# A change to a kernel

A Trainium2 kernel in raw Bass. Each change is traced through the code before it is run; then its result is given, and at the end why.

## The inputs

From the reference program:

~~~python
kernel_name = 'mk_lm_tower_d1_tok_ids1024_r4_8096b7'
~~~

The reference program's inputs, by name, type and shape:

~~~text
x: int32 [32, 128]
L0_tok_emb_W: float32 [256, 64]
L0_tok_emb_b: float32 [256]
L0_tok_Wq: float32 [256, 256]
L0_tok_bq: float32 [256]
L0_tok_Wk: float32 [256, 256]
L0_tok_bk: float32 [256]
L0_tok_Wv: float32 [256, 256]
L0_tok_bv: float32 [256]
L0_tok_Wo: float32 [256, 256]
L0_tok_bo: float32 [256]
L0_attn_Wq: float32 [256, 256]
L0_attn_Wk: float32 [256, 256]
L0_attn_Wv: float32 [256, 256]
L0_attn_Wbeta: float32 [256, 16]
L0_attn_Wg: float32 [256, 256]
L0_attn_Wout: float32 [256, 256]
L0_attn_ln_g: float32 [256]
L0_attn_ln_b: float32 [256]
L0_ffn_gate_w: float32 [32, 256]
L0_ffn_gate_b: float32 [32]
L0_ffn_w1: float32 [32, 257, 1024]
L0_ffn_w2: float32 [32, 1025, 256]
~~~

## The kernel

This version passes the check below. Parts that the changes do not touch are left out, as marked.

~~~python
import concourse.bass as bass
from concourse import mybir
from contextlib import ExitStack
F32 = mybir.dt.float32
I32 = mybir.dt.int32
ALU = mybir.AluOpType
ACT = mybir.ActivationFunctionType
AX = mybir.AxisListType
P = 128
B, T = 32, 128
E, C = 256, 64
H, D = 16, 16
X, HID, TOPK = 32, 1024, 8
KT = E // P
PAIRS = B // 2
HP = H // 2
GB = P // H
QB = P // X
QUADS = B // QB
NPROJ = 4 * E + H
HT = HID // P
# ... lines 22 to 24 left out
START = 16
class Chain:
    def __init__(self, eng, sem):
        self.eng, self.sem, self.base, self.k, self.i, self.per, self.first = eng, sem, 0, 0, None, 0, 0
# ... lines 29 to 32 left out
    def link(self, ins):
        self.k += 1
        ins.then_inc(self.sem, 1)
        self.eng.wait_ge(self.sem, self.value())
    def enter(self, i, per, first=0):
        self.base, self.k, self.i, self.per, self.first = self.base + self.k, 0, i, per, first
# ... lines 39 to 41 left out
def tower(nc, a, out):
    with ExitStack() as life:
        sems = {}
        fresh = []
        def sem(name):
            assert name not in sems, name
            sems[name] = life.enter_context(nc.semaphore(name))
            if "chain" not in name:
                fresh.append(sems[name])
            return sems[name]
        def sb(ctx, name, shape, dt=F32, side=None):
            return ctx.enter_context(nc.sbuf_tensor(name, shape, dt, **({"side": side} if side else {})))
        def pb(ctx, name, width):
            return ctx.enter_context(nc.psum_tensor(name, [P, width], F32))
        def start(sp):
            for s in fresh:
                sp.sem_inc(s, START)
            fresh.clear()
        m = {"start": start, "vch": Chain(nc.vector, sem("v_chain")), "pch": Chain(nc.gpsimd, sem("p_chain"))}
        m["rec_out"] = nc.dram_tensor("rec_out", [B, E, T], F32, kind="Internal").ap()
# ... lines 62 to 77 stand in the diff
            token_attention(nc, a, m, sem, lambda n, s, d=F32: sb(front, n, s, d))
        m["tab"] = sb(held, "tab", [P, PAIRS, 4, E])
        for name, shape in (("newton", [P, 4 * H]), ("norm2", [P, 2, 2 * H]), ("rnorm", [P, 2, 2 * H]),
                            ("sq", [P, 2, 2 * H, D]), ("beta", [P, PAIRS, H])):
            m[name] = sb(held, name, shape)
        with ExitStack() as front:
            recurrent_inputs(nc, a, m, sem, lambda n, s, d=F32: sb(front, n, s, d))
        with ExitStack() as mid:
# ... lines 86 to 102 stand in the diff
    nc.vector.tensor_tensor(tmp, six[:, :, 1], six[:, :, 4], ALU.subtract)
    nc.vector.tensor_tensor(mean, six[:, :, 1], six[:, :, 4], ALU.add)
    ch.link(nc.vector.tensor_tensor(var, six[:, :, 2], six[:, :, 5], ALU.add))
    nc.vector.scalar_tensor_tensor(tmp, tmp, 0.25, tmp, ALU.mult, ALU.mult)
    nc.vector.tensor_scalar(mean, mean, 0.5, None, ALU.mult)
    ch.link(nc.vector.tensor_scalar(var, var, 1.0 / E, eps, ALU.mult, ALU.add))
    return nc.vector.tensor_tensor(var, var, tmp, ALU.add)
# ... lines 110 to 112 left out
    for _ in range(3):
# ... lines 114 to 118 left out
def token_attention(nc, a, m, sem, sb):
    ident, onehot, h_tab = m["ident"], m["onehot"], m["h_tab"]
# ... lines 121 to 132 left out
    cnt, stats6, same_half = m["cnt"], m["stats6"], m["same_half"]
# ... lines 134 to 143 left out
    with ExitStack() as ctx:
        ps = [ctx.enter_context(nc.psum_tensor(f"s_ps{i}", [P, 512], F32)) for i in range(8)]
        block = ctx.enter_context(nc.Block())
        ld_w = [sem(f"ld_w{n}") for n in range(4)]
        ld_e, ld_bq, ld_bv, ld_x = (sem(n) for n in ("ld_e", "ld_bq", "ld_bv", "ld_x"))
        id_ok, bq_ok, masks, w_tp, w_cp = (sem(n) for n in ("id_ok", "bq_ok", "masks", "w_tp", "w_cp"))
        emb_ok, q_mm, q_ok, k_ok = (sem(n) for n in ("emb_ok", "q_mm", "q_ok", "k_ok"))
        s_mm, e_tp, c_dg, c_mm, c1_ok, ln_ok = (sem(n) for n in ("s_mm", "e_tp", "c_dg", "c_mm", "c1_ok", "ln_ok"))
        def weights(eng, n):
            w = ("L0_tok_Wq", "L0_tok_Wk", "L0_tok_Wv", "L0_tok_Wo")[n]
            eng.dma_start(w_nat[:, n], a[w].rearrange("(k p) i -> p k i", p=P)).then_inc(ld_w[n], 16)
        @block.sync
        def _(sp):
            for n in range(2):
                weights(sp, n)
            for s in range(2):
                src = a["x"].rearrange("(s r) t -> s (r t)", s=2)[s]
                sp.dma_start(tok[s * C:(s + 1) * C].rearrange("p r t -> p (r t)"), src.partition_broadcast(C))\
                    .then_inc(ld_x, 16)
            for n in range(2, 4):
                weights(sp, n)
        @block.scalar
        def _(act):
# ... lines 167 to 173 left out
            def copy_weights(n):
                act.wait_ge(w_tp, START + n + 1)
                nc.scalar.copy(w_t[:, n], ps[n][:].rearrange("p (k o) -> p k o", k=KT)).then_inc(w_cp, 1)
# ... lines 177 to 199 left out
        def _(pool):
            pch = m["pch"]
            pch.link(nc.gpsimd.memset(ident[:], 0.0))
            nc.gpsimd.affine_select(out=ident[:], in_=ident[:], compare_op=ALU.not_equal, fill=1.0, base=0,
                                    pattern=[[-1, P]], channel_multiplier=1).then_inc(id_ok, 1)
            for s in range(2):
                pch.link(nc.gpsimd.iota(cid[s * C:(s + 1) * C], pattern=[[0, 1]], base=0, channel_multiplier=1,
                                        allow_small_or_imprecise_dtypes=True))
            pch.link(nc.gpsimd.memset(m["mhalf"][:], -0.5))
            for s in range(2):
                pch.link(nc.gpsimd.memset(row_half[s * C:(s + 1) * C, s:s + 1], 1.0))
                pch.link(nc.gpsimd.memset(row_half[s * C:(s + 1) * C, 1 - s:2 - s], 0.0))
            pch.link(nc.gpsimd.memset(col_head[:], 1.0))
            pch.link(nc.gpsimd.affine_select(out=col_head[:], in_=col_head[:], compare_op=ALU.is_ge, fill=0.0,
                                             base=0, pattern=[[-D, GB]], channel_multiplier=1))
            pch.link(nc.gpsimd.affine_select(out=col_head[:], in_=col_head[:], compare_op=ALU.is_ge, fill=0.0,
                                             base=D - 1, pattern=[[D, GB]], channel_multiplier=-1))
            pch.link(nc.gpsimd.memset(same_half[:], 0.0))
            for s in range(2):
                pch.link(nc.gpsimd.memset(same_half[s * C:(s + 1) * C, s * C:(s + 1) * C], 1.0))
            pool.wait_ge(id_ok, START + 1)
            nc.gpsimd.tensor_tensor(ident64[:], ident[:, 0:C], ident[:, C:P], ALU.add).then_inc(masks, 1)
            pch.link(nc.gpsimd.memset(m["sel"][:], 0.0))
            for q in range(4):
                pch.link(nc.gpsimd.tensor_copy(m["sel"][:, q].rearrange("p (h q) -> p h q", q=4)[:, :, q], col_head[:]))
            pool.wait_ge(ld_bq, START + 32)
            nc.gpsimd.tensor_scalar(bq_s[:], bqk[:, 0], float(D) ** -0.5, None, ALU.mult).then_inc(bq_ok, 1)
        @block.vector
        def _(dve):
# ... lines 229 to 239 left out
            nc.vector.tensor_scalar(cnt1[:], cnt[:], 1.0, None, ALU.max).then_inc(c1_ok, 1)
# ... lines 241 to 251 left out
            nc.vector.tensor_tensor(log_diag[:], ident64[:].unsqueeze(1).broadcast_to([P, PAIRS, C]),
                                    cnt1[:].unsqueeze(2).broadcast_to([P, PAIRS, C]), ALU.mult).then_inc(c_dg, 1)
# ... lines 254 to 257 left out
            half = row_half[:].unsqueeze(1)
# ... lines 259 to 262 left out
        def _(pe):
# ... lines 264 to 307 left out
    with ExitStack() as ctx:
        def sbx(n, s):
            return ctx.enter_context(nc.sbuf_tensor(n, s, F32))
# ... lines 311 to 313 left out
        half = [sbx(f"half{i}", [P, H, C // 2]) for i in range(2)]
# ... lines 315 to 320 left out
        ps_t = ctx.enter_context(nc.psum_tensor("ps_t", [P, HP * P], F32))
# ... lines 322 to 324 left out
        block = ctx.enter_context(nc.Block())
# ... lines 326 to 335 left out
        def turns(work, enter=None):
# ... lines 337 to 341 left out
        def run(eng, work, enter=None, leave=None):
# ... lines 343 to 356 left out
        def _(sp):
            m["start"](sp)
            w_all = m["w_all"]
            for n, w in enumerate(("L0_attn_Wq", "L0_attn_Wk", "L0_attn_Wv", "L0_attn_Wg")):
                sp.dma_start(w_all[:, :, n * E:(n + 1) * E], a[w].rearrange("(k p) o -> p k o", p=P)).then_inc(ld_a, 16)
            sp.dma_start(w_all[:, :, 4 * E:], a["L0_attn_Wbeta"].rearrange("(k p) o -> p k o", p=P)).then_inc(ld_a, 16)
        @block.gpsimd
        def _(pool):
            def logits(i, s):
                pool.wait_ge(ex_ok[s], START + i)
                nc.gpsimd.tensor_tensor(logit[s][:], score[:],
                                        logc[:, bass.ds(2 * i + s, 1)].broadcast_to([P, H, C]), ALU.add)\
                    .then_inc(sc_ok[s], 1)
            def partial_sums(i, s):
                p = prob[s][:].rearrange("p (h c) -> p h c", c=C)
                pool.wait_ge(ex_ok[s], START + i + 1)
                pool.wait_ge(rd_ok[s], START + i)
                nc.gpsimd.tensor_tensor(half[s][:], p[:, :, 0:C // 2], p[:, :, C // 2:], ALU.add).then_inc(hf_ok[s], 1)
                if s == 1:
                    return
                pool.wait_ge(hf_ok[s], START + i + 1)
                nc.gpsimd.tensor_tensor(quarter[s][:], half[s][:, :, 0:C // 4], half[s][:, :, C // 4:], ALU.add)\
                    .then_inc(dn_ok[s], 1)
            def work(p0, p1, p2, p3):
                if p0:
                    logits(*p0)
                if p1:
                    partial_sums(*p1)
            run(nc.gpsimd, work)
        @block.vector
        def _(dve):
# ... lines 388 to 409 left out
            def work(p0, p1, p2, p3):
# ... lines 411 to 420 left out
        def _(act):
# ... lines 422 to 442 left out
            def work(p0, p1, p2, p3):
# ... lines 444 to 455 left out
        def _(pe):
# ... lines 457 to 485 left out
            def work(p0, p1, p2, p3):
# ... lines 487 to 499 left out
IB = 4
UT = 2 * IB * T
def recurrent_inputs(nc, a, m, sem, sb):
    ident, h_tab, g_tab = m["ident"], m["h_tab"], m["g_tab"]
    cnt, stats6, same_half, tab = m["cnt"], m["stats6"], m["same_half"], m["tab"]
# ... lines 505 to 515 left out
    with ExitStack() as ctx:
# ... lines 517 to 521 left out
        ps = [ctx.enter_context(nc.psum_tensor(f"st_ps{i}", [P, 512], F32)) for i in range(2)]
# ... lines 523 to 525 left out
        block = ctx.enter_context(nc.Block())
# ... lines 527 to 533 left out
        def _(sp):
            m["start"](sp)
        @block.vector
        def _(dve):
# ... lines 538 to 555 left out
            def rows(i, s):
# ... lines 557 to 596 left out
        def _(act):
# ... lines 598 to 631 left out
        def _(pe):
# ... lines 633 to 678 left out
class Unit:
    def __init__(self, i, n):
        while n >= 2 * UN:
            i, n = i + 1, n - 2 * UN
        while n < 0:
            i, n = i - 1, n + 2 * UN
        self.i, self.n = i, n
        self.u = 2 * UN * i + n
        self.pair, self.s = 2 * i + n // UN, n // UN
        self.v = 4 * i + n // 4
        self.k, self.block = n // 4 % 2, n % 4
        self.first = n % UN == 0
def recurrence(nc, a, m, sem, sb, pb):
    ident, onehot, tab, sel, rec_out = m["ident"], m["onehot"], m["tab"], m["sel"], m["rec_out"]
# ... lines 693 to 706 left out
    with ExitStack() as ctx:
        block = ctx.enter_context(nc.Block())
# ... lines 709 to 711 left out
        o_st = [sem(f"rec_st{k}") for k in range(KT)]
        o_w, o_ld = sem("o_w"), [sem(f"o_ld{i}") for i in range(2)]
        m["o_st"], m["o_w"], m["o_ld"] = o_st, o_w, o_ld
        @block.sync
        def _(sp):
            m["start"](sp)
            dst = rec_out.rearrange("(i b r) (k m j) t -> i r k j m b t", b=2, r=2, k=KT, j=IB)
            def store(i, w):
                v = 4 * i + w
                sp.wait_ge(oe_ok, START + v + 1)
                for ii in range(IB):
                    sp.dma_start(dst[bass.ds(i, 1), w // 2, w % 2, ii].rearrange("o m b t -> (o m) b t"),
                                 osb[w % 2][32 * ii:32 * ii + 32]).then_inc(o_st[w % 2], 16)
            load_output_constants(sp, a, m, o_w)
            for q in range(2):
                for w in range(4):
                    store(q, w)
                for k in range(KT):
                    sp.wait_ge(o_st[k], START + 64 * 2 * (q + 1))
                load_quad(sp, m, q)
            with nc.sync.Fori(2, TURNS - 1) as i:
                for w in range(4):
                    store(i, w)
            for w in range(3):
                store(TURNS - 1, w)
            m["last_store"] = lambda: store(TURNS - 1, 3)
        @block.gpsimd
        def _(pool):
            def readout(i, n):
                x = Unit(i, n)
                pool.wait_ge(sc_ok, START + x.u + 1)
                pool.wait_ge(sm_ok, START + x.u - 1)
                if x.first:
                    pool.wait_ge(q_ok, START + x.pair + 1)
                nc.gpsimd.tensor_tensor(read[n % 2][:], state[n % 4][:].rearrange("p (b i t) -> p b i t", b=2, i=IB),
                                        q_pos[x.s][:, :, x.k].unsqueeze(2).broadcast_to([P, 2, IB, T]), ALU.mult)\
                    .then_inc(rd_ok, 1)
            def late_updates(i, n):
                x = Unit(i, n)
                pool.wait_ge(u_mm, START + x.u - 4)
                k_feat = tab[:, bass.ds(x.pair, 1), 1, x.k * P:(x.k + 1) * P].rearrange("p o c -> p (o c)")
                out, feat = table_views(m, utab, x, 1, 1)
                nc.gpsimd.tensor_tensor(out, feat, k_feat.rearrange("p (h j) -> p h j", j=D).unsqueeze(1)
                                        .broadcast_to([P, D // 2, HB, D]), ALU.mult).then_inc(t_pool, 1)
            def turn(i, last=False):
                for n in range(2 * UN):
                    readout(i, n)
                    if n % 4 == 1 and not (last and n > 2 * UN - 4):
                        late_updates(i, n + 3)
            late_updates(0, 0)
            with nc.gpsimd.Fori(0, TURNS - 1) as i:
                turn(i)
            turn(TURNS - 1, last=True)
        @block.scalar
        def _(act):
# ... lines 767 to 793 left out
            def mirror(i, n):
                x = Unit(i, n)
                act.wait_ge(t_dve, START + 3 * x.v + 1)
                rows = xtab[x.k][:].rearrange("p i (h j) -> p i h j", j=D)
                nc.scalar.copy(rows[:, D // 2:, :, 0:D // 2],
                               rows[:, 0:D // 2, :, D // 2:].rearrange("p j h i -> p i h j")).then_inc(t_act, 1)
# ... lines 800 to 821 left out
        def _(dve):
            ch = m["vch"]
            def tables(i, n, piece):
                x = Unit(i, n)
                which, half = ((0, 0), (1, 0), (0, 1))[piece]
# ... lines 827 to 829 left out
                cols = slice(half * D // 2, D)
# ... lines 831 to 858 left out
        def _(pe):
# ... lines 860 to 865 left out
            def expand(dst, col, stationary, pos):
                last = None
                for b in range(2):
                    rows = slice(b * C, (b + 1) * C)
# ... lines 870 to 904 left out
            def sums(i, n):
# ... lines 906 to 909 left out
                for ii in range(IB):
                    last = nc.tensor.matmul(ps_o[32 * ii:32 * ii + 32, x.k * 256:(x.k + 1) * 256], sel[:, x.block],
                                            read[n % 2][:, :, ii], start=x.block == 0, stop=x.block == IB - 1,
                                            skip_group_check=True)
# ... lines 914 to 938 left out
def table_views(m, dst, x, which, half):
    rows = slice(half * D // 2, (half + 1) * D // 2)
    feat = m["tab"][:, bass.ds(x.pair, 1), 2 + which, x.k * P:(x.k + 1) * P].rearrange("p o (h i) -> p i (o h)", i=D)
    return (dst[x.k][:, rows].rearrange("p i (h j) -> p i h j", j=D),
            feat[:, rows].unsqueeze(3).broadcast_to([P, D // 2, HB, D]))
def load_output_constants(eng, a, m, done):
    eng.dma_start(m["w_out"][:], a["L0_attn_Wout"].rearrange("(k p) o -> p k o", p=P)).then_inc(done, 16)
    for n, w in enumerate(("L0_attn_ln_g", "L0_attn_ln_b")):
        eng.dma_start(m["ln_gb"][:, n], a[w].rearrange("(k p) -> p k", p=P), allow_slow_non_contiguous=True)\
            .then_inc(done, 16)
    eng.dma_start(m["gw"][:], a["L0_ffn_gate_w"]).then_inc(done, 16)
    for j in range(QB):
        eng.dma_start(m["gb"][j * X:(j + 1) * X], a["L0_ffn_gate_b"].unsqueeze(1)).then_inc(done, 16)
# ... lines 952 to 958 stand in the diff
    gw_t = sb("gw_t", [P, KT, X])
    bn = sb("bn_q", [P, 2, QB, 6])
    mv = sb("mv_q", [P, 2, QB, 2])
    ve = sb("ve_q", [P, 2, QB])
# ... lines 963 to 970 stand in the diff
    nmx = sb("nmx", [P, 1])
    den = sb("den", [P, 1])
    rden = sb("rden_q", [P, 1])
    pr = sb("pr", [P, T])
    top8 = sb("top8", [P, TOPK])
    rep = sb("rep", [P, T])
    pm_t = sb("pm_t", [P, P])
    msb = sb("msb", [P, E])
    with ExitStack() as ctx:
        ps_a = ctx.enter_context(nc.psum_tensor("pq_a", [P, QB, E], F32))
        ps_z = ctx.enter_context(nc.psum_tensor("pq_z", [P, KT, QB, T], F32))
        ps_h = ctx.enter_context(nc.psum_tensor("pq_h", [P, 2, 512], F32))
        ps_l = ctx.enter_context(nc.psum_tensor("pq_l", [P, 512], F32))
        ps_m = ctx.enter_context(nc.psum_tensor("pq_m", [P, 512], F32))
        names = ("o_gwt", "o_gwt_ok", "o_at", "o_bn", "o_pow", "o_zn", "o_zt", "o_ev", "o_gt", "o_y", "o_h", "o_hc",
                 "o_bn2", "o_pow2", "o_x", "o_xt", "o_xtok", "o_lg", "o_nm", "o_ex", "o_pm", "o_pt", "o_ptok", "o_mm",
# ... lines 987 to 1025 stand in the diff
                pch.link(nc.gpsimd.tensor_tensor(rs[:, 0], ve[:, 0], mhalf[:, 0:QB], ALU.pow))
                nc.gpsimd.tensor_tensor(shift[:], neg[:], rs[:, 0], ALU.mult).then_inc(o_pow, 1)
            def second_root(q):
                pool.wait_ge(o_bn2, START + q + 1)
                nc.gpsimd.tensor_tensor(rs[:, 1], ve[:, 1], mhalf[:, 0:QB], ALU.pow).then_inc(o_pow2, 1)
            def work(t, live):
                if live(t):
# ... lines 1033 to 1040 stand in the diff
            def copy_sums(q):
                act.wait_ge(o_mm, START + q + 1)
                nc.scalar.copy(msb[:], ps_m[:, 0:E]).then_inc(o_mmc, 1)
            def copy_merged(q):
                act.wait_ge(o_mt, START + q + 1)
                nc.scalar.copy(merged[:, :, :, QB * q:QB * (q + 1)],
# ... lines 1047 to 1063 left out
            def copy_h2(q):
                act.wait_ge(o_h, START + q + 1)
                nc.scalar.copy(h2[:, QB * q:QB * (q + 1)].rearrange("p j e -> p (j e)"),
                               ps_h[:].rearrange("p s n -> p (s n)")).then_inc(o_hc, 1)
            def scale_rows(q):
                act.wait_ge(o_zt, START + q + 1)
                act.wait_ge(o_h, START + max(q - 1, 0))
# ... lines 1071 to 1075 left out
            def work(t, live):
# ... lines 1077 to 1086 left out
                if live(t - 1):
                    exponential(t - 1)
                if live(t + 2):
# ... lines 1090 to 1102 stand in the diff
                ch.link(last)
                for j in range(QB):
                    last = nc.vector.bn_aggr(mv[:, n, j], bn[:, n, j])
                ch.link(last)
            def input_statistics(q):
# ... lines 1108 to 1111 left out
                nc.vector.tensor_scalar(ve[:, 0], mv[:, 0, :, 1], EPS, None, ALU.add).then_inc(o_bn, 1)
            def h2_statistics(q):
                dve.wait_ge(o_hc, START + q + 1)
                statistics(h2[:, QB * q:QB * (q + 1)], 1)
                nc.vector.tensor_scalar(ve[:, 1], mv[:, 1, :, 1], EPS, None, ALU.add).then_inc(o_bn2, 1)
# ... lines 1117 to 1128 left out
            def softmax_input(q):
                dve.wait_ge(o_lg, START + q + 1)
                ch.link(nc.vector.tensor_scalar(lg[:], ps_l[:, 0:T], gb[:, 0:1], None, ALU.add))
                nc.vector.tensor_reduce(nmx[:], lg[:], AX.X, ALU.max, negate=True).then_inc(o_nm, 1)
# ... lines 1133 to 1141 left out
            def work(t, live):
# ... lines 1143 to 1148 left out
                if live(t - 1):
                    pick(t - 1)
                if live(t):
# ... lines 1152 to 1168 stand in the diff
                for j in range(QB):
                    for k in range(KT):
                        last = nc.tensor.transpose(ps_a[:, j, k * P:(k + 1) * P], ao[q % 2][:, j, k], ident[:])
                last.then_inc(o_at, 1)
            def merge(q):
                pe.wait_ge(o_ptok, START + q + 1)
                for j in range(QB):
                    last = nc.tensor.matmul(ps_m[j * X:(j + 1) * X, 0:E], pm_t[:, j * X:(j + 1) * X], x2[q % 2][:, j],
# ... lines 1177 to 1184 left out
            def transpose_x2(q):
                pe.wait_ge(o_x, START + q + 1)
                pe.wait_ge(o_ev, START + min(q + 3, QUADS))
# ... lines 1188 to 1191 left out
            def project(q, half):
                if half == 0:
                    pe.wait_ge(o_y, START + q + 1)
                cols = slice(half * E, (half + 1) * E)
# ... lines 1196 to 1198 left out
                for s in range(2):
                    rows = slice(s * C, (s + 1) * C)
                    last = nc.tensor.matmul(ps_h[:, s, cols], onehot[rows, 2 * q + half], h_tab[rows, 2 * q + half],
                                            start=False, stop=True)
                if half == 1:
                    last.then_inc(o_h, 1)
# ... lines 1205 to 1212 left out
            def gates(q):
                pe.wait_ge(o_hc, START + q)
                for k in range(KT):
                    for pp in range(2):
                        for s in range(2):
                            rows = slice(s * C, (s + 1) * C)
                            at = (2 * k + pp) * T
# ... lines 1220 to 1229 left out
            def transpose_picks(q):
                pe.wait_ge(o_pm, START + q + 1)
                pe.wait_ge(o_mc, START + q)
                nc.tensor.transpose(ps_m[:, 0:P], picked[:, q], ident[:]).then_inc(o_pt, 1)
            def work(t, live):
# ... lines 1235 to 1240 left out
                if live(t - 1):
                    if t == 1:
                        pe.wait_ge(o_gwt_ok, START + 1)
# ... lines 1244 to 1250 left out
                if live(t + 3):
                    transpose_in(t + 3)
                if live(t - 1):
# ... lines 1254 to 1266 stand in the diff
            transpose_sums(QUADS - 3)
            transpose_x2(QUADS - 1)
            transpose_picks(QUADS - 2)
            logits(QUADS - 1)
            merge(QUADS - 2)
            transpose_sums(QUADS - 2)
# ... lines 1273 to 1318 stand in the diff
    GROUPS = X // QB
    with ExitStack() as ctx:
        ps = ctx.enter_context(nc.psum_tensor("ps_e", [P, 8, 512], F32))
        ps_1 = [ps[:, 2 * s:2 * s + 2].rearrange("p n c -> p (n c)") for s in range(2)]
        ps_t = ps[:, 4:6].rearrange("p n (h q) -> p (n h) q", q=P)
        ps_2 = [ps[:, 6 + s] for s in range(2)]
        ps_s = ps[:, 0:4].rearrange("p n (q e) -> p (n q) e", e=E)
        ps_q = [ps[:, 4 * s:4 * s + 4] for s in range(2)]
# ... lines 1327 to 1337 stand in the diff
                eng.dma_start(dst[q, s], h2[:, QB * q + 2 * s:QB * q + 2 * s + 2]).then_inc(f_out[s], 16)
            eng.wait_ge(f_out[s], START + 16 * QUADS)
        @block.scalar
# ... lines 1341 to 1353 stand in the diff
            def store(g):
                act.wait_ge(eo_ok, START + g + 1)
                act.dma_start(exp_out[QB * g:QB * (g + 1)].rearrange("x b e -> (x b) e"),
                              eo[:, g % 2]).then_inc(eo_st[g % 2], 16)
            for g in range(GROUPS):
                hidden(g)
                if 0 < g < GROUPS - 1:
                    store(g - 1)
                if g + 2 < GROUPS:
# ... lines 1363 to 1368 stand in the diff
            store_rows(act, 1)
# ... lines 1370 to 1388 stand in the diff
            ch = m["vch"]
            blocks = ident[:].rearrange("p (x b) -> p x b", b=B)
            nc.vector.memset(at_expert[:], 0.0)
            nc.vector.memset(strip[:], 0.0)
# ... lines 1393 to 1418 stand in the diff
                    nc.vector.tensor_tensor(spread, at_row[:].unsqueeze(2).broadcast_to([P, B, X]),
# ... lines 1420 to 1426 stand in the diff
                nc.vector.tensor_tensor(rows, ps_q[q % 2][:, :, 0:E], rows, ALU.add).then_inc(f_add, 1)
        @block.tensor
        def _(pe):
            def first_layer(g):
# ... lines 1431 to 1444 stand in the diff
                    last = nc.tensor.matmul(ps_1[s][:, cols], sel[s][:].rearrange("x j b -> x (j b)"), b1[:, cols],
                                            start=False, stop=True, skip_group_check=True)
                last.then_inc(h1_mm, 1)
            def transpose_hidden(g):
                pe.wait_ge(gl, START + g + 1)
                pe.wait_ge(htok, START + 2 * g)
                for h in range(2):
                    for n in range(h * HT // 2, (h + 1) * HT // 2):
                        last = nc.tensor.transpose(ps_t[:, n], hg[:].rearrange("q (p n) -> q n p", n=HT)[:, n], ident[:])
                    last.then_inc(ht, 1)
            def second_bias(g):
                pe.wait_ge(eo_ok, START + g - 1)
                nc.tensor.matmul(ps_2[g % 2][:, 0:E], sel[g % 2][:].rearrange("x j b -> x (j b)"), b2[:],
# ... lines 1458 to 1470 stand in the diff
                    at = QUADS - 1 - q
                    for j in range(QB):
                        rows = slice(j * X, (j + 1) * X)
                        last = nc.tensor.matmul(ps_t[rows, q], strip[rows, at:at + X], picked[rows, q],
                                                start=True, stop=True)
                last.then_inc(row_mm, 1)
            def spread_rows():
                pe.wait_ge(row_ok, SPREAD)
                pe.wait_ge(gl, START + GROUPS)
# ... lines 1480 to 1482 left out
                last.then_inc(row_mm, 1)
            def rows_of_last():
                pe.wait_ge(eo_ok, START + GROUPS)
# ... lines 1486 to 1489 left out
                last.then_inc(row_mm, 1)
            def output_stored(q):
                if q > 1:
                    pe.wait_ge(f_add, START + q - 1)
                for j in range(QB):
                    rows = slice(j * X, (j + 1) * X)
                    nc.tensor.matmul(ps_q[q % 2][:, j, 0:E], picked[rows, q], oq[rows, q], start=True, stop=False)
            def output_last(q):
                for j in range(QB):
                    rows = slice(j * X, (j + 1) * X)
# ... lines 1500 to 1517 stand in the diff
            second_layer(GROUPS - 1, 0)
            pe.wait_ge(row_ok, SUMS)
            output_stored(0)
            second_layer(GROUPS - 1, 1)
            rows_of_last()
            pe.wait_ge(row_ok, ROWS)
            output_last(0)
            for q in range(1, QUADS):
# ... lines 1526 to 1546 left out
~~~

## The check

Each version is built for the chip and then run in the instruction-level simulator with its race detector on. The run must end, and the outputs must be finite and agree with the reference within bounds. A version can fail by a data race, a semaphore race, a deadlock, NaN or inf, wrong values, a read of memory that it has not written, or a refusal by the build. The simulator fills memory that was never written with NaN and refuses most reads of bytes that still belong to an earlier tile.

## Change 1, to the kernel above

~~~diff
--- before.py
+++ after.py
@@ -62,16 +62,21 @@
         m["exp_out"] = nc.dram_tensor("exp_out", [X, B, E], F32, kind="Internal").ap()
         m["ident"] = sb(life, "ident", [P, P])
         m["mhalf"] = sb(life, "mhalf", [P, PAIRS])
-        for name, shape in (("w_out", [P, KT, E]), ("ln_gb", [P, 2, KT]), ("gb", [P, 1])):
+        for name, shape in (("ln_gb", [P, 2, KT]), ("gb", [P, 1])):
             m[name] = sb(life, name, shape)
-        tables = life.enter_context(ExitStack())
-        m["h_tab"] = sb(tables, "h_tab", [P, PAIRS, E], side="right")
-        m["g_tab"] = sb(tables, "g_tab", [P, PAIRS, E], side="right")
-        m["onehot"] = sb(tables, "onehot", [P, PAIRS, T], side="right")
-        m["ao"] = [sb(tables, f"ao{i}", [P, QB, KT, T], side="right") for i in range(2)]
-        m["sel"] = sb(tables, "sel", [P, 4, 32], side="right")
-        for name, shape in (("cnt", [P, PAIRS]), ("stats6", [P, PAIRS, 6]), ("same_half", [P, P]), ("gw", [X, E])):
-            m[name] = sb(tables, name, shape, side="right")
+        pair_tab = sb(life, "pair_tab", [P, PAIRS, 2, E], side="right")
+        late = sb(life, "late", [P, QB * HID], side="right")
+        misc = sb(life, "misc", [P, HID], side="right")
+        m["h_tab"], m["g_tab"] = pair_tab[:, :, 0], pair_tab[:, :, 1]
+        m["onehot"] = late[:, 0:PAIRS * T].rearrange("p (r t) -> p r t", t=T)
+        m["ao"] = [late[:, PAIRS * T + i * HID:PAIRS * T + (i + 1) * HID].rearrange("p (j k t) -> p j k t", k=KT, t=T)
+                   for i in range(2)]
+        m["w_out"] = misc[:, 0:KT * E].rearrange("p (k e) -> p k e", k=KT)
+        m["gw"] = misc[0:X, KT * E:KT * E + E]
+        m["sel"] = misc[:, 768:896].rearrange("p (q c) -> p q c", c=32)
+        m["same_half"] = misc[:, 896:1024]
+        for name, shape in (("cnt", [P, PAIRS]), ("stats6", [P, PAIRS, 6])):
+            m[name] = sb(life, name, shape, side="right")
         held = life.enter_context(ExitStack())
         m["w_all"] = sb(held, "w_all", [P, KT, NPROJ])
         with ExitStack() as front:
@@ -86,17 +91,16 @@
             recurrence(nc, a, m, sem, lambda n, s, d=F32: sb(mid, n, s, d), lambda n, w: pb(mid, n, w))
         held.close()
         for name, shape in (("h2", [P, B, E]), ("picked", [P, QUADS, T]), ("merged", [P, KT, X, B]),
-                            ("b1_sb", [X, HID]), ("b2_sb", [X, E])):
+                            ("zy", [P, 3 * HID]), ("early", [P, 5, QB, HID])):
             m[name] = sb(life, name, shape)
-        weights = life.enter_context(ExitStack())
-        m["w1_sb"] = [sb(weights, "w1_sb0", [P, QB, KT, HID])]
-        m["w2_sb"] = [sb(weights, "w2_sb0", [P, QB, HT, E])]
+        rows = pair_tab[:].rearrange("p (s j r) w e -> p s j (r w e)", s=2, j=QB)
+        blocks = [[(0, m["early"][:, n])] for n in range(5)] + [[(0, rows[:, n])] for n in range(2)]
+        blocks += [[(0, late[:].rearrange("p (j n) -> p j n", j=QB))],
+                   [(0, m["zy"][:].rearrange("p (j n) -> p j n", j=QB - 1)), (QB - 1, misc[:].unsqueeze(1))]]
+        m["wt"] = Slots(a, blocks, [sem(f"wt_ld{n}") for n in range(len(blocks))])
+        m["stored"] = pair_tab[:, 0:PAIRS // 2].rearrange("p r w e -> p (r w e)")
         with ExitStack() as mid:
-            def replace_tables():
-                tables.close()
-                m["w1_sb"].append(sb(weights, "w1_sb1", [P, QB, KT, HID], side="right"))
-                m["w2_sb"].append(sb(weights, "w2_sb1", [P, QB, HT, E], side="right"))
-            recurrent_outputs(nc, a, m, sem, lambda n, s, d=F32: sb(mid, n, s, d), replace_tables)
+            recurrent_outputs(nc, a, m, sem, lambda n, s, d=F32: sb(mid, n, s, d))
         with ExitStack() as last:
             experts(nc, a, m, sem, lambda n, s, d=F32: sb(last, n, s, d), out)
 def row_statistics(nc, ch, six, mean, var, tmp, eps):
@@ -952,7 +956,7 @@
 def load_quad(eng, m, i):
     eng.dma_start(m["ao"][i % 2][:].rearrange("p j k t -> p (j k) t"),
                   m["rec_out"][QB * i:QB * (i + 1)].rearrange("b (k p) t -> p (b k) t", p=P)).then_inc(m["o_ld"][i % 2], 16)
-def recurrent_outputs(nc, a, m, sem, sb, replace_tables):
+def recurrent_outputs(nc, a, m, sem, sb):
     ident, onehot, h_tab, g_tab, mhalf, ao = m["ident"], m["onehot"], m["h_tab"], m["g_tab"], m["mhalf"], m["ao"]
     h2, picked, merged = m["h2"], m["picked"], m["merged"]
     w_out, ln_gb, gw, gb = m["w_out"], m["ln_gb"], m["gw"], m["gb"]
@@ -963,8 +967,9 @@
     rs = sb("rs_q", [P, 2, QB])
     neg, shift = sb("neg_q", [P, QB]), sb("shift_q", [P, QB])
     idle = sb("idle", [P, TOPK])
-    z = sb("z_q", [P, QB, E])
-    y_t = [sb(f"y_t{i}", [P, 2, KT, 2, T]) for i in range(2)]
+    z = m["zy"][:, 0:HID].rearrange("p (j e) -> p j e", e=E)
+    y_t = [m["zy"][:, (i + 1) * HID:(i + 2) * HID].rearrange("p (s k q t) -> p s k q t", s=2, k=KT, q=2)
+           for i in range(2)]
     x2 = [sb(f"x2_{i}", [P, QB, E]) for i in range(2)]
     x2_t = sb("x2_t", [P, KT, QB, T])
     lg = sb("lg_q", [P, T])
@@ -987,39 +992,41 @@
                  "o_mmc", "o_mt", "o_mc")
         (o_gwt, o_gwt_ok, o_at, o_bn, o_pow, o_zn, o_zt, o_ev, o_gt, o_y, o_h, o_hc, o_bn2, o_pow2, o_x, o_xt, o_xtok,
          o_lg, o_nm, o_ex, o_pm, o_pt, o_ptok, o_mm, o_mmc, o_mt, o_mc) = (sem(n) for n in names)
-        w1_ld, w2_ld = ([[sem(f"{n}{s}{h}") for h in range(2)] for s in range(2)] for n in ("w1_ld", "w2_ld"))
-        o_ld, o_w, o_st = m["o_ld"], m["o_w"], m["o_st"]
-        wbias = sem("wbias")
-        m["w1_ld"], m["w2_ld"], m["wbias"] = w1_ld, w2_ld, wbias
+        o_ld, o_w, o_st, wt = m["o_ld"], m["o_w"], m["o_st"], m["wt"]
         pch, ch = m["pch"], m["vch"]
-        def each_step(tail, work):
-            for t in range(QUADS - 1, QUADS + 2) if tail else range(-3, QUADS - 1):
+        def each_step(work, end=QUADS + 2):
+            for t in range(-3, end):
                 work(t, lambda q: 0 <= q < QUADS)
-        def sync_program(sp, tail):
+        block = ctx.enter_context(nc.Block())
+        @block.sync
+        def _(sp):
             m["start"](sp)
-            if tail:
-                for h in range(2):
-                    load_w1(sp, a, QB, h, m["w1_sb"][1], w1_ld[1])
-                for h in range(2):
-                    load_w2(sp, a, QB, h, m["w2_sb"][1], w2_ld[1])
-                return
             m["last_store"]()
             for k in range(KT):
                 sp.wait_ge(o_st[k], START + 64 * PAIRS)
             def load(q):
                 sp.wait_ge(o_at, START + q - 1)
                 load_quad(sp, m, q)
-            load(2)
-            load(3)
-            load_bias(sp, a, m, wbias)
-            for h in range(2):
-                load_w1(sp, a, 0, h, m["w1_sb"][0], w1_ld[0])
+            for q in range(2, 4):
+                load(q)
+            for n in range(2):
+                wt.load_all(sp, n)
             load(4)
-            for h in range(2):
-                load_w2(sp, a, 0, h, m["w2_sb"][0], w2_ld[0])
-            for q in range(5, QUADS):
+            for n in range(2, 4):
+                wt.load_all(sp, n)
+            load(5)
+            wt.load_all(sp, 4)
+            for q in range(6, QUADS):
                 load(q)
-        def gpsimd_program(pool, tail):
+            sp.wait_ge(o_h, START + QUADS // 2)
+            wt.load_all(sp, 5)
+            for j in range(QB):
+                sp.wait_ge(o_h, START + QUADS // 2 + j + 1)
+                wt.load(sp, 6, j, j + 1)
+            for n in range(7, len(wt.blocks)):
+                wt.load_all(sp, n)
+        @block.gpsimd
+        def _(pool):
             def first_root(q):
                 pool.wait_ge(o_bn, START + q + 1)
                 pool.wait_ge(o_zn, START + q)
@@ -1033,8 +1040,9 @@
                     second_root(t)
                 if live(t + 3):
                     first_root(t + 3)
-            each_step(tail, work)
-        def scalar_program(act, tail):
+            each_step(work)
+        @block.scalar
+        def _(act):
             def copy_picks(q):
                 act.wait_ge(o_pt, START + q + 1)
                 nc.scalar.copy(pm_t[:], ps_m[:, 0:P]).then_inc(o_ptok, 1)
@@ -1090,13 +1098,13 @@
                     scale_rows(t + 2)
                 if live(t - 1):
                     copy_picks(t - 1)
-            if not tail:
-                nc.scalar.preload_act_table(ACT.Exp)
-                act.wait_ge(o_gwt, START + 1)
-                nc.scalar.copy(gw_t[:], ps_l[:, 0:KT * X].rearrange("p (k x) -> p k x", k=KT)).then_inc(o_gwt_ok, 1)
-                act.wait_ge(o_w, START + 16 * 8)
-            each_step(tail, work)
-        def vector_program(dve, tail):
+            nc.scalar.preload_act_table(ACT.Exp)
+            act.wait_ge(o_gwt, START + 1)
+            nc.scalar.copy(gw_t[:], ps_l[:, 0:KT * X].rearrange("p (k x) -> p k x", k=KT)).then_inc(o_gwt_ok, 1)
+            act.wait_ge(o_w, START + 16 * 8)
+            each_step(work)
+        @block.vector
+        def _(dve):
             def statistics(src, n):
                 for j in range(QB):
                     last = nc.vector.bn_stats(bn[:, n, j], src[:, j])
@@ -1152,17 +1160,16 @@
                     normalise_h2(t)
                 if live(t + 3):
                     input_statistics(t + 3)
-            if not tail:
-                dve.wait_ge(o_w, START + 16 * 8)
-                each_step(tail, work)
-                return
+            dve.wait_ge(o_w, START + 16 * 8)
+            each_step(work, QUADS - 1)
             h2_statistics(QUADS - 1)
             softmax_input(QUADS - 2)
             normalise_h2(QUADS - 1)
             pick(QUADS - 2)
             softmax_input(QUADS - 1)
             pick(QUADS - 1)
-        def tensor_program(pe, tail):
+        @block.tensor
+        def _(pe):
             def transpose_in(q):
                 pe.wait_ge(o_ld[q % 2], START + 16 * (q // 2) + 16)
                 pe.wait_ge(o_zn, START + q)
@@ -1254,13 +1261,11 @@
                     transpose_picks(t - 1)
                 if live(t + 1):
                     project(t + 1, 1)
-            if not tail:
-                pe.wait_ge(o_w, START + 16 * 8)
-                for k in range(KT):
-                    last = nc.tensor.transpose(ps_l[:, k * X:(k + 1) * X], gw[:, k * P:(k + 1) * P], ident[0:X, 0:X])
-                last.then_inc(o_gwt, 1)
-                each_step(tail, work)
-                return
+            pe.wait_ge(o_w, START + 16 * 8)
+            for k in range(KT):
+                last = nc.tensor.transpose(ps_l[:, k * X:(k + 1) * X], gw[:, k * P:(k + 1) * P], ident[0:X, 0:X])
+            last.then_inc(o_gwt, 1)
+            each_step(work, QUADS - 1)
             transpose_x2(QUADS - 2)
             merge(QUADS - 3)
             logits(QUADS - 2)
@@ -1273,46 +1278,51 @@
             transpose_picks(QUADS - 1)
             merge(QUADS - 1)
             transpose_sums(QUADS - 1)
-        for tail in (False, True):
-            if tail:
-                replace_tables()
-            with nc.Block() as block:
-                @block.sync
-                def _(sp):
-                    sync_program(sp, tail)
-                @block.scalar
-                def _(act):
-                    scalar_program(act, tail)
-                @block.gpsimd
-                def _(pool):
-                    gpsimd_program(pool, tail)
-                @block.vector
-                def _(dve):
-                    vector_program(dve, tail)
-                @block.tensor
-                def _(pe):
-                    tensor_program(pe, tail)
-def load_bias(eng, a, m, done):
-    eng.dma_start(m["b1_sb"][:], a["L0_ffn_w1"][:, E]).then_inc(done, 16)
-    eng.dma_start(m["b2_sb"][:], a["L0_ffn_w2"][:, HID]).then_inc(done, 16)
-def load_w1(eng, a, x, h, dst, done):
-    eng.dma_start(dst[:, :, h],
-                  a["L0_ffn_w1"][bass.ds(x, QB), 0:E].rearrange("x (p k) n -> k p x n", k=KT)[h]).then_inc(done[h], 16)
-def load_w2(eng, a, x, h, dst, done):
-    half = slice(h * HT // 2, (h + 1) * HT // 2)
-    eng.dma_start(dst[:, :, half].rearrange("p x n e -> p x (n e)"),
-                  a["L0_ffn_w2"][bass.ds(x, QB), 0:HID].rearrange("x (p h n) e -> h p x (n e)", h=2, n=HT // 2)[h])\
-        .then_inc(done[h], 16)
+def expert_halves():
+    order = [(1, g, h) for g in range(2) for h in range(2)]
+    for g in range(X // QB):
+        order += [(2, g, h) for h in range(2)]
+        if g + 2 < X // QB:
+            order += [(1, g + 2, h) for h in range(2)]
+    return order
+class Slots:
+    def __init__(self, a, blocks, sems):
+        self.a, self.blocks, self.sems = a, blocks, sems
+        self.order = expert_halves()
+        self.at = {key: n for n, key in enumerate(self.order)}
+        self.counts = [START] * len(blocks)
+        self.landed = [[] for _ in self.order]
+    def source(self, n):
+        layer, g, h = self.order[n]
+        if layer == 1:
+            return self.a["L0_ffn_w1"][QB * g:QB * (g + 1), 0:E].rearrange("x (p k) n -> k p x n", k=KT)[h]
+        return self.a["L0_ffn_w2"][QB * g:QB * (g + 1), 0:HID].rearrange("x (p h n) e -> h p x (n e)", h=2, n=HT // 2)[h]
+    def block(self, n, j, cols):
+        j0, ap = next((j0, ap) for j0, ap in reversed(self.blocks[n % len(self.blocks)]) if j0 <= j)
+        return ap[:, j - j0, cols]
+    def load(self, eng, n, j0, j1, cols=slice(0, HID)):
+        s = n % len(self.blocks)
+        first, ap = next((f, ap) for f, ap in reversed(self.blocks[s]) if f <= j0)
+        self.counts[s] += 16
+        self.landed[n].append(self.counts[s])
+        eng.dma_start(ap[:, j0 - first:j1 - first, cols], self.source(n)[:, j0:j1, cols]).then_inc(self.sems[s], 16)
+    def load_all(self, eng, n):
+        starts = [f for f, _ in self.blocks[n % len(self.blocks)]] + [QB]
+        for j0, j1 in zip(starts, starts[1:]):
+            self.load(eng, n, j0, j1)
+    def wait(self, eng, n, part=-1):
+        eng.wait_ge(self.sems[n % len(self.blocks)], self.landed[n][part])
 def experts(nc, a, m, sem, sb, out):
     ident, merged, exp_out, h2, picked = m["ident"], m["merged"], m["exp_out"], m["h2"], m["picked"]
-    w1, w2, b1, b2, w1_ld, w2_ld = m["w1_sb"], m["w2_sb"], m["b1_sb"], m["b2_sb"], m["w1_ld"], m["w2_ld"]
+    wt, stored = m["wt"], m["stored"]
+    b1, b2 = sb("b1_sb", [X, HID]), sb("b2_sb", [X, E])
     sel = [sb(f"sel{s}", [X, QB, B]) for s in range(2)]
     hg = sb("hg", [P, HID])
     h_t = sb("h_t", [P, HT, P])
     eo = sb("eo", [P, 2, E])
-    oq = sb("oq", [P, QUADS, E])
-    last_rows = sb("last_rows", [P, E])
-    last_picks = sb("last_picks", [P, QUADS, T])
+    oq = stored[:, 0:QUADS * E].rearrange("p (q e) -> p q e", e=E)
+    last_picks = stored[:, QUADS * E:QUADS * (E + T)].rearrange("p (q t) -> p q t", t=T)
+    last_rows = stored[:, QUADS * (E + T):QUADS * (E + T) + E]
     strip = sb("strip", [P, QUADS + X])
     at_row, at_expert = sb("at_row", [P, B]), sb("at_expert", [P, X])
     spread = merged[:, 0]
@@ -1327,11 +1337,14 @@
         ps_p = ps[:, 4, 0:E]
         block = ctx.enter_context(nc.Block())
         sel_ok, h1_mm, gl, ht, htok, eo_ok = (sem(n) for n in ("sel_ok", "h1_mm", "gl", "ht", "htok", "eo_ok"))
-        l1, l2, eo_st, f_out = ([sem(f"{n}{s}") for s in range(2)] for n in ("l1_", "l2_", "eo_st", "z_out"))
+        eo_st, f_out = ([sem(f"{n}{s}") for s in range(2)] for n in ("eo_st", "z_out"))
+        wbias, wt_done = sem("wbias"), sem("wt_done")
         row_ok, row_mm, f_ld, f_mm, f_add = (sem(n) for n in ("row_ok", "row_mm", "z_ld", "z_mm", "z_add"))
-        STRIP, PICKS, SPREAD, SUMS, ROWS = range(START + 1, START + 6)
+        STRIP, ZEROS, PICKS, SPREAD, SUMS, ROWS = range(START + 1, START + 7)
         PICKS_MM, SPREAD_MM, ROWS_MM = range(START + 1, START + 4)
         dst = out.rearrange("(s q p) t e -> q s t p e", s=2, p=2)
+        def after(eng, layer, g, h):
+            eng.wait_ge(wt_done, START + wt.at[layer, g, h] + 1)
         def store_rows(eng, s):
             for q in range(QUADS):
                 eng.wait_ge(f_add, START + q + 1)
@@ -1341,13 +1354,15 @@
         def _(act):
             def selections(g):
                 if g > 1:
-                    act.wait_ge(l2[g % 2], START + 2 * (g // 2))
+                    after(act, 2, g - 2, 1)
                 nc.scalar.copy(sel[g % 2][:], ident[0:X, QB * g:QB * (g + 1)].unsqueeze(2)
                                .broadcast_to([X, QB, B])).then_inc(sel_ok, 1)
             def hidden(g):
                 act.wait_ge(h1_mm, START + g + 1)
                 act.wait_ge(ht, START + 2 * g)
                 nc.scalar.activation(hg[:], ps_1[g % 2], ACT.Gelu).then_inc(gl, 1)
+            act.dma_start(b1[:], a["L0_ffn_w1"][:, E]).then_inc(wbias, 16)
+            act.dma_start(b2[:], a["L0_ffn_w2"][:, HID]).then_inc(wbias, 16)
             selections(0)
             selections(1)
             nc.scalar.preload_act_table(ACT.Gelu)
@@ -1363,6 +1378,7 @@
                     selections(g + 2)
             for s in range(2):
                 act.wait_ge(eo_st[s], START + 16 * (GROUPS // 2 - 1))
+            act.wait_ge(row_ok, ZEROS)
             src = exp_out.rearrange("x (q j) e -> j x q e", j=QB)
             for j in range(QB):
                 act.dma_start(oq[j * X:j * X + STORED], src[j, 0:STORED]).then_inc(f_ld, 16)
@@ -1370,19 +1386,13 @@
         @block.sync
         def _(sp):
             m["start"](sp)
-            def first_weights(g):
-                for h in range(2):
-                    sp.wait_ge(l1[g % 2], START + 2 * (g // 2) - 1 + h)
-                    load_w1(sp, a, QB * g, h, w1[g % 2], w1_ld[g % 2])
-            def second_weights(g):
-                for h in range(2):
-                    sp.wait_ge(l2[g % 2], START + 2 * (g // 2) - 1 + h)
-                    load_w2(sp, a, QB * g, h, w2[g % 2], w2_ld[g % 2])
-            first_weights(2)
-            for g in range(2, GROUPS):
-                if g + 1 < GROUPS:
-                    first_weights(g + 1)
-                second_weights(g)
+            for n in range(len(wt.blocks), len(wt.order)):
+                sp.wait_ge(wt_done, START + n - len(wt.blocks) + 1)
+                if n < len(wt.order) - 1:
+                    wt.load_all(sp, n)
+                else:
+                    for part in range(2):
+                        wt.load(sp, n, 0, QB, slice(part * HID // 2, (part + 1) * HID // 2))
             store_rows(sp, 0)
         @block.vector
         def _(dve):
@@ -1393,26 +1403,29 @@
             ch.link(nc.vector.reduce_sum(at_row[:], blocks.rearrange("p x b -> p b x"), AX.X))
             nc.vector.tensor_copy(strip[:].rearrange("p (x q) -> p q x", q=QUADS)[:, QUADS - 1, 0:QB],
                                   at_row[:, X - QB:X]).then_inc(row_ok, 1)
-            nc.vector.memset(oq[:], 0.0)
             ch.link(nc.vector.reduce_sum(at_expert[:, STORED:STORED + QB], blocks, AX.X))
-            dve.wait_ge(row_mm, PICKS_MM)
-            nc.vector.tensor_copy(last_picks[:], ps_t).then_inc(row_ok, 1)
             def hidden(g, h):
                 dve.wait_ge(ht, START + 2 * g + h + 1)
                 half = slice(h * HT // 2, (h + 1) * HT // 2)
                 nc.vector.tensor_copy(h_t[:, half], ps_t[:, half]).then_inc(htok, 1)
             def results(g):
-                dve.wait_ge(l2[g % 2], START + 2 * (g // 2) + 2)
+                after(dve, 2, g, 1)
                 if g > 1:
                     dve.wait_ge(eo_st[g % 2], START + 16 * (g // 2))
                 nc.vector.tensor_copy(eo[:, g % 2], ps_2[g % 2][:, 0:E]).then_inc(eo_ok, 1)
             for g in range(GROUPS):
+                if g == GROUPS - 3:
+                    after(dve, 1, GROUPS - 2, 1)
+                    nc.vector.memset(oq, 0.0).then_inc(row_ok, 1)
+                if g == GROUPS - 2:
+                    dve.wait_ge(row_mm, PICKS_MM)
+                    nc.vector.tensor_copy(last_picks, ps_t).then_inc(row_ok, 1)
                 for h in range(2):
                     hidden(g, h)
                 if g == GROUPS - 1:
                     dve.wait_ge(row_mm, SPREAD_MM)
                     dve.wait_ge(f_ld, START + 16 * QB)
-                    nc.vector.tensor_tensor(oq[:], oq[:], ps_s, ALU.add).then_inc(row_ok, 1)
+                    nc.vector.tensor_tensor(oq, oq, ps_s, ALU.add).then_inc(row_ok, 1)
                 results(g)
                 if g == GROUPS - 2:
                     dve.wait_ge(h1_mm, START + GROUPS)
@@ -1420,7 +1433,7 @@
                                             at_expert[:].unsqueeze(1).broadcast_to([P, B, X]), ALU.mult)\
                         .then_inc(row_ok, 1)
             dve.wait_ge(row_mm, ROWS_MM)
-            nc.vector.tensor_copy(last_rows[:], ps_p).then_inc(row_ok, 1)
+            nc.vector.tensor_copy(last_rows, ps_p).then_inc(row_ok, 1)
             for q in range(QUADS):
                 dve.wait_ge(f_mm, START + q + 1)
                 rows = h2[:, QB * q:QB * (q + 1)]
@@ -1431,14 +1444,17 @@
                 s = g % 2
                 pe.wait_ge(gl, START + g - 1)
                 for k in range(KT):
-                    pe.wait_ge(w1_ld[s][k], START + 16 * (g // 2) + 16)
+                    n_half = wt.at[1, g, k]
+                    wt.wait(pe, n_half)
                     for n in range(2):
                         cols = slice(n * 512, (n + 1) * 512)
                         for j in range(QB):
                             last = nc.tensor.matmul(ps_1[s][j * B:(j + 1) * B, cols], merged[:, k, QB * g + j],
-                                                    w1[s][:, j, k, cols], start=k == 0, stop=False,
+                                                    wt.block(n_half, j, cols), start=k == 0, stop=False,
                                                     skip_group_check=True)
-                    last.then_inc(l1[s], 1)
+                    last.then_inc(wt_done, 1)
+                if g == 0:
+                    pe.wait_ge(wbias, START + 32)
                 pe.wait_ge(sel_ok, START + g + 1)
                 for n in range(2):
                     cols = slice(n * 512, (n + 1) * 512)
@@ -1458,13 +1474,17 @@
                                  start=True, stop=False, skip_group_check=True)
             def second_layer(g, h):
                 s = g % 2
-                pe.wait_ge(w2_ld[s][h], START + 16 * (g // 2) + 16)
+                n_half = wt.at[2, g, h]
+                wt.wait(pe, n_half, 0)
                 pe.wait_ge(htok, START + 2 * g + h + 1)
                 for n in range(h * HT // 2, (h + 1) * HT // 2):
+                    if n % (HT // 2) == HT // 4:
+                        wt.wait(pe, n_half)
                     for j in range(QB):
                         last = nc.tensor.matmul(ps_2[s][j * B:(j + 1) * B, 0:E], h_t[:, n, j * B:(j + 1) * B],
-                                                w2[s][:, j, n], start=False, stop=n == HT - 1, skip_group_check=True)
-                last.then_inc(l2[s], 1)
+                                                wt.block(n_half, j, slice(n % (HT // 2) * E, (n % (HT // 2) + 1) * E)),
+                                                start=False, stop=n == HT - 1, skip_group_check=True)
+                last.then_inc(wt_done, 1)
             def picks_of_last():
                 pe.wait_ge(row_ok, STRIP)
                 for q in range(QUADS):
@@ -1500,18 +1520,19 @@
                     last = nc.tensor.matmul(ps_q[q % 2][:, j, 0:E], last_picks[rows, q], last_rows[rows],
                                             start=False, stop=True)
                 last.then_inc(f_mm, 1)
-            pe.wait_ge(m["wbias"], START + 32)
             first_layer(0)
-            picks_of_last()
             first_layer(1)
-            pe.wait_ge(row_ok, PICKS)
             for g in range(GROUPS - 1):
                 transpose_hidden(g)
                 second_bias(g)
                 for h in range(2):
                     second_layer(g, h)
+                if g == GROUPS - 3:
+                    picks_of_last()
                 if g + 2 < GROUPS:
                     first_layer(g + 2)
+                if g == GROUPS - 3:
+                    pe.wait_ge(row_ok, PICKS)
             transpose_hidden(GROUPS - 1)
             second_bias(GROUPS - 1)
             spread_rows()
~~~

### Trace

1. Hunks in order.
 - tower: h_tab/g_tab become views of `pair_tab` [P,16,2,256]; onehot and ao become views of `late` [P,4096]; w_out, gw, sel and same_half become views of `misc` [P,1024]. All live for the whole kernel.
 - tower after `held.close()`: `zy` [P,3072], `early` [P,5,4,1024], nine weight slots with semaphores wt_ld0..8, and `stored` over the first half of pair_tab.
 - recurrent_outputs: z and y_t become views of zy; the two blocks merge into one; sync loads halves 0 to 8 there.
 - `Slots` and `expert_halves` are new.
 - experts: oq, last_picks and last_rows become views of stored; b1 and b2 load from the scalar queue; `wt_done` replaces l1/l2; ZEROS is added; picks_of_last moves.

2. Layout. PAIRS*T = 16*128 = 2048; ao0 is late 2048:3072 and ao1 is 3072:4096, with QB = 128/32 = 4, HID = QB*KT*T = 1024. misc: w_out 0:512, gw 512:768 on 32 partitions, sel 768:896 (4*32 = 128), same_half 896:1024. No overlap. `m["ao"][i % 2][:]` on a view with three free dims is legal indexing. `gw` is used as `gw[:, k*P:(k+1)*P]`, 32 rows. `m["sel"][:, q]` gives [P,32]. All fit.

3. Space. New persistent bytes per partition: pair_tab 32 KiB, late 16, misc 4, cnt/stats6 under 1 KiB, ident 0.5. After held closes: h2 32 KiB, picked 8*128*4 = 4, merged 2*32*32*4 = 8, zy 12, early 80. Sum 52+0.5+0.5+136 = about 189 KiB. The mid phase of recurrent_outputs adds x2 2*4 = 8, x2_t 4, lg 0.5, pr, rep, pm_t 0.5 each, msb 1, gw_t 0.25, small rest; 189+15.5 = 204.5, plus left-out tiles at lines 952-958 or so. The skill gives about 208 KiB usable, so this needs bytes.
 pair_tab 32768, late 16384, misc 4096, cnt 64, stats6 384, ident 512, mhalf 64, ln_gb 16, gb 4: 54292. h2 32768, picked 4096, merged 8192, zy 12288, early 81920: 139264. Total 193556.
 Mid: gw_t 256, bn 192, mv 64, ve 32, rs 32, neg+shift 32, idle 32, x2 8192, x2_t 4096, lg 512, nmx, den, rden 12, pr 512, top8 32, rep 512, pm_t 512, msb 1024: 16044. Total 209600 bytes against about 208 KiB. It fits by about 3,200, padding aside (about 25 small tiles, at most 32 bytes each, under 800).
 Experts: b1 4096, b2 1024, sel 2*4*32*4 = 1024, hg 4096, h_t 8*128*4 = 4096, eo 2048, strip 160, at_row 128, at_expert 128: 16800. Total 210356, still about 2,500 below, with the left-out lines not shown. Closed as far as printed.

4. Earlier phases: tables formerly held 16+16+8+8+0.5 KiB plus cnt, stats6, same_half and gw; w_out was 2 KiB. Now 52 KiB plus the small ones; about the same. The growth is negligible.

5. Do the mid-phase reuse orders hold? Slots 0-4 are `early`, allocated partly where held (tab) lay. Sync loads them at the start of the outputs block, after the recurrence block's end. The passing code also wrote new tiles there in the next block. But `m["last_store"]()` still reads osb from the recurrence's `mid`, which has closed.
 Could osb be overwritten by early's loads? last_store waits oe_ok and issues four DMAs; then sp waits `o_st[k] >= START+64*PAIRS` for both k, so all stores have landed before load(2) and wt.load. But z, zy, x2 are written by other engines; those begin after o_ld, o_w, and could overlap osb. The old version had the same kind of exposure, with h2 first at that base. The tiles move: the old order after h2, picked, merged was b1, b2, w1 32 KiB, w2 32 KiB, then z. Now zy follows merged at offset 44 KiB, and early precedes x2 and others.
 osb's address: after held is opened, inside mid, above tab (16*4*256*4 = 64 KiB), w_all (2*1040*4 = 8.1 KiB), newton 256 and so on (about 7 KiB). w_all is allocated first in held, tab next. So mid starts about 80 KiB above the base. zy at 44-56 KiB lies inside tab; early at 56-136 KiB covers part of the mid of the recurrence. early is written only by sync DMA after the o_st waits. x2 etc. lie at 136 KiB and up; the recurrence's mid holds state, read, utab, xtab and osb, in left-out lines, so whether osb reaches 136+ is not determined. bn, mv, gw_t written early by vector would be at risk only then. Formerly these tiles sat at base+44+5+64 = 113 KiB and above.

6. Slot views. rows = pair_tab[:] "p (s j r) w e -> p s j (r w e)", s=2, j=4, r=2: r*w*e = 1024. Slot 5 covers pairs 0..7, slot 6 pairs 8..15. Slot 6's part j covers pairs 8+2j, 9+2j. The r w e group is contiguous, so a merge is legal.
 Who reads pair_tab? project(q) reads `h_tab[rows, 2*q+half]`, g_tab likewise in gates(q) or left-out project lines. Quad q uses pairs 2q, 2q+1. Sync waits o_h >= START+4 for slot 5: projects 0..3 finished with pairs 0..7. But is g_tab read by gates(q), which runs later or earlier than project(q)? gates waits `o_hc >= START+q`, that is h2 of quad q-1 copied, so gates(q) precedes y and project(q) (o_gt precedes o_y in the names). project waits o_y >= q+1, which needs gates(q). So by o_h q+1, gates(q) matmuls are complete. g_tab read by gates covered. Slot 6 part j waits o_h >= START+4+j+1, that is project(4+j) done: pairs 8+2j, 9+2j. Right. o_h comes from the last matmul of project; TensorE matmuls complete in order, as the Trainium skill's TensorE page states.

7. Slot 7 is late: onehot and ao. Waited through o_h >= START+8 (j=3), so all projects are done: onehot's last printed reads are project and gates. ao is read by transpose_in (PE, earlier than project) and by which others? input_statistics(q) reads either ao or ps_a; both precede z, o_zn, zt, y, h. Is onehot read in experts? Not printed. Closed.

8. Slot 8: zy + misc. zy's z and y_t: z(7) and y_t(7) feed project(7), o_h final = 8. Is z or y_t read later? scale_rows writes y_t before o_y. Does normalise_h2 use z? It writes x2 from h2 by its names. misc: w_out read by project (left-out lines 1196-1198), gw by the first transpose, sel and same_half earlier. h_tab is not in misc. Closed. Slot 8's second block (3, misc.unsqueeze(1)): [P,1,1024], j0=3. load_all gives starts [0,3,4]: loads (0,3) and (3,4), counts 32. landed[8] = [START+16, START+32].

9. Two DMAs on one semaphore. For slot 8, the first use waits landed: `wt.wait(pe, n_half)` uses part -1, START+32, both. Half 8 in order: order = 4 of layer 1 (0-3), g=0: (2,0,0)=4, (2,0,1)=5, (1,2,0)=6, (1,2,1)=7, (2,1,0)=8, (2,1,1)=9, (1,3,0)=10... Half 8 is (2,1,0), layer 2: `wt.wait(pe, n_half, 0)` waits START+16 with two parts in flight on one semaphore. Can START+16 be met by a mix? Parts are j 0-2 and j 3, and the loop reads `for j in range(QB)` at n=0, all four j, after waiting only part 0. The full wait comes at n % 4 == 2 only. HT = 8, HT//2 = 4, HT//4 = 2. So for n = 0 and 1, block(8, 3, cols) reads misc before the second load is ordered.

10. Does another wait order it? The wait for half 8 in second_layer(1,0): wait(pe, 8, 0) is START+16, then htok. htok concerns DVE copies only. Earlier PE waits: first_layer(2) runs after second_layer(0,*) and before second_layer(1,0), waiting halves 6 and 7, on semaphores wt_ld6 and wt_ld7. Does the block end order the DMA? The outputs block ends with engines joined; DMAs on sync issued there are awaited only by semaphore. So nothing on wt_ld8 beyond START+16 precedes the read of misc at j=3. The skill states that two in-flight DMAs sharing a semaphore let the 16 be filled by a mixture.
 Likewise half 6 (slot 6): four loads, landed 16..64, layer (1,2,0), waits part -1: START+64. Fine.
 Does the mod-9 cycle give other two-part waits? n=17, 26, 35: slot 8. Order by g: for g from 0 to 5, base 4+4g: (2,g,0),(2,g,1),(1,g+2,0),(1,g+2,1); g=6 gives 28,29; g=7 gives 30,31. Total 32. n=17: 17-4=13, g=3, r=1: (2,3,1), again second_layer with part 0 reading j=3. n=26: 22, g=5, r=2: first layer, full.

11. Was part 0 intended for n=31 only? n=31 is (2,7,1) with column halves, where part 0 covers cols 0:512, exactly n%4 = 0,1. There the wait also suits only if the two DMAs on one semaphore land apart: START+...+16 can be met by increments of both. That is the same hazard again, in the last half.

12. Remaining places. wt_done increments in order on PE: first_layer 0,1 give 4, then second 2, first 2: matches order. Sync n waits n-9+1 completed. Memset of oq at g=5 follows after (1,6,1), index 4+4*4+3=23; stored is slot 5, with users n=5,14,23, and n=32 absent. picks_of_last into ps_t at g=5 after second_layer(5); memset and copy at g=6: PICKS matches the order STRIP, ZEROS, PICKS. No cycle: PE waits PICKS, DVE waits PICKS_MM; hidden(6) follows.

13. Weighing. The certain structural fault is in steps 9 to 11: reading misc (j=3) for half 8 under a wait of START+16, when the second load and mixed increments are not ordered, and the two partial loads of n=31 sharing one count. A race detector should report it first at half 8, as a wait that different increments can meet: two DMAs in flight both increment wt_ld8 and the wait takes an intermediate value. The data race on misc's bytes is the neighbouring result, but the semaphore check falls at the wait itself, before the matmul's read. The forecast is a semaphore race, with a data race next.

Verdict before the run: it fails with a semaphore race (chance of passing: 6 in 100).

### Result

The version failed with a semaphore race.

~~~text
SemaphoreRace: PE (I-5704) waits for semaphore $207 wt_ld8 >= 32, which can be met by SP (I-4050) (incremented it to 32) and also by SP (I-4051) (incremented it to 48): on hardware the wait may pass after either.
~~~

## Trying a fix

Step 9 found it: PE's wait wt_ld8 >= 32 is START+16 for half 8, and SP's I-4050 (j 0 to 2) and I-4051 (j 3) both count there, to 32 and 48. Step 11's half 31 repeats the slip on wt_ld4 and is mended too.

~~~diff
--- before.py
+++ after.py
@@ -98,5 +98,5 @@
         blocks += [[(0, late[:].rearrange("p (j n) -> p j n", j=QB))],
                    [(0, m["zy"][:].rearrange("p (j n) -> p j n", j=QB - 1)), (QB - 1, misc[:].unsqueeze(1))]]
-        m["wt"] = Slots(a, blocks, [sem(f"wt_ld{n}") for n in range(len(blocks))])
+        m["wt"] = Slots(a, blocks, [sem(f"wt_ld{n}") for n in range(len(blocks) + 1)])
         m["stored"] = pair_tab[:, 0:PAIRS // 2].rearrange("p r w e -> p (r w e)")
         with ExitStack() as mid:
@@ -1291,5 +1291,5 @@
         self.order = expert_halves()
         self.at = {key: n for n, key in enumerate(self.order)}
-        self.counts = [START] * len(blocks)
+        self.counts = [START] * len(sems)
         self.landed = [[] for _ in self.order]
     def source(self, n):
@@ -1301,10 +1301,11 @@
         j0, ap = next((j0, ap) for j0, ap in reversed(self.blocks[n % len(self.blocks)]) if j0 <= j)
         return ap[:, j - j0, cols]
-    def load(self, eng, n, j0, j1, cols=slice(0, HID)):
+    def load(self, eng, n, j0, j1, cols=slice(0, HID), lane=None):
         s = n % len(self.blocks)
+        lane = s if lane is None else lane
         first, ap = next((f, ap) for f, ap in reversed(self.blocks[s]) if f <= j0)
-        self.counts[s] += 16
-        self.landed[n].append(self.counts[s])
-        eng.dma_start(ap[:, j0 - first:j1 - first, cols], self.source(n)[:, j0:j1, cols]).then_inc(self.sems[s], 16)
+        self.counts[lane] += 16
+        self.landed[n].append((lane, self.counts[lane]))
+        eng.dma_start(ap[:, j0 - first:j1 - first, cols], self.source(n)[:, j0:j1, cols]).then_inc(self.sems[lane], 16)
     def load_all(self, eng, n):
         starts = [f for f, _ in self.blocks[n % len(self.blocks)]] + [QB]
@@ -1312,5 +1313,6 @@
             self.load(eng, n, j0, j1)
     def wait(self, eng, n, part=-1):
-        eng.wait_ge(self.sems[n % len(self.blocks)], self.landed[n][part])
+        lane, count = self.landed[n][part]
+        eng.wait_ge(self.sems[lane], count)
 def experts(nc, a, m, sem, sb, out):
     ident, merged, exp_out, h2, picked = m["ident"], m["merged"], m["exp_out"], m["h2"], m["picked"]
@@ -1393,5 +1395,6 @@
                 else:
                     for part in range(2):
-                        wt.load(sp, n, 0, QB, slice(part * HID // 2, (part + 1) * HID // 2))
+                        wt.load(sp, n, 0, QB, slice(part * HID // 2, (part + 1) * HID // 2),
+                                len(wt.blocks) if part else None)
             store_rows(sp, 0)
         @block.vector
@@ -1476,5 +1479,5 @@
                 s = g % 2
                 n_half = wt.at[2, g, h]
-                wt.wait(pe, n_half, 0)
+                wt.wait(pe, n_half, 0 if n_half == len(wt.order) - 1 else -1)
                 pe.wait_ge(htok, START + 2 * g + h + 1)
                 for n in range(h * HT // 2, (h + 1) * HT // 2):
~~~

Halves 8 and 17 now wait for both parts before any matmul. Half 31 keeps its split: part 0 counts on wt_ld4, part 1 on the new wt_ld9, which no other load uses. The tenth semaphore still leaves fewer than the w1_ld, w2_ld, l1 and l2 sets needed. What remains is a hidden fault in reused memory, such as osb or a left-out reader of a slot, since the run stopped at the first race. Chance of passing: 77 in 100.

The patched version passed the check.

The run confirms that the message and the slip found in halves 8, 17 and 31 are gone; the patched version was not run on a chip. The patch cures the fault: no wait takes an intermediate count while both parts count on one semaphore. Halves 8 and 17 give up the wait for part 0 alone, which never covered their reads of j 3; half 31 keeps its own. Outside half 31, the wait at `HT // 4` now only repeats the first. The forecast's doubt about reused memory did not come true in this run.

## Why change 1 failed

Of the counts on a semaphore, only the full count of all DMAs in flight together on it shows that a given one of them has landed. The message applies that rule, and the Trainium skill's DMA page has the same: two in-flight DMAs on one semaphore let a wait pass before the first has landed.

Before the change, each `w2_ld[s][h]` had one load in flight, and the next load waited on `l2` for the matmuls that read the previous one.

With the change, a chip could multiply by weights not yet landed (not run).

The trace in hindsight. The forecast was right. Steps 9 and 10 decided it, and step 13 placed the message at the wait.

Step 10 is false in "n=17, 26, 35": there are 32 halves, 0 to 31, so slot 8 is reused at 17 and 26, as its own "Total 32" implies. Step 9 opens with part -1 for the first use of slot 8, which its own later sentences correct to part 0. Step 12 is false in "memset and copy at g=6": the memset stands at `g == GROUPS - 3`, which is 5, as the same step says earlier, and only the copy is at 6. Step 5's "about 7 KiB" is 5888 bytes by the printed shapes, and its "gw_t written early by vector" is false: `nc.scalar.copy(gw_t[:], ...)` writes it. Step 3 is false in "left-out tiles at lines 952-958 or so": those lines stand in the diff and allocate no tile. Step 7 is false in "project and gates": of the printed lines only `project` reads `onehot`. The forecast rested on none of these.

Steps 5 to 8 rested in part on left-out lines; the space doubt of step 3 and the overlap doubt of step 5 are answered by the patched version, which keeps that layout, the overlap doubt in the simulator only.

To carry over. When a transfer is split into several DMAs on one semaphore, check each wait for an intermediate count: any DMA whose increment is ordered neither after the wait nor after the increments that it counts may help to meet it. Also compare what the following loop reads with what that part alone brings.
